# A change to a kernel

A Trainium2 kernel in raw Bass. Each change is traced through the code before it is run; then its result is given, and at the end why.

## The inputs

The reference program's inputs, by name, type and shape:

~~~text
L0_attn_X: float32 [8, 512, 128]
L0_attn_W_in: float32 [128, 4096]
L0_attn_b_in: float32 [4096]
L0_attn_W_out: float32 [1024, 128]
L0_attn_b_out: float32 [128]
L0_ffn_W1: float32 [8, 128, 512]
L0_ffn_b1: float32 [8, 512]
L0_ffn_W2: float32 [8, 512, 128]
L0_ffn_b2: float32 [8, 128]
L0_ffn_Wr: float32 [128, 8]
L0_ffn_br: float32 [8]
L1_attn_W_q: float32 [128, 128]
L1_attn_b_q: float32 [128]
L1_attn_W_k: float32 [128, 128]
L1_attn_b_k: float32 [128]
L1_attn_W_v: float32 [128, 128]
L1_attn_b_v: float32 [128]
L1_attn_W_o: float32 [128, 128]
L1_attn_b_o: float32 [128]
L1_ffn_w_router: float32 [128]
L1_ffn_w_block: float32 [128, 128]
~~~

## The kernel

This version passes the check below. Parts that the changes do not touch are left out, as marked.

~~~python
from contextlib import ExitStack
import numpy as np
import concourse.bass as bass
from concourse import mybir
ALU = mybir.AluOpType
ACT = mybir.ActivationFunctionType
AX = mybir.AxisListType
F32 = mybir.dt.float32
F32R = mybir.dt.float32r
P = 128
B, T, D = 8, 512, 128
NC = T // P
H0, E0 = 16, 64
PAIRS = H0 // 2
QUADS = H0 // 4
ATT_EPS = 1e-4
LN_EPS = 1e-5
NE, FF = 8, 512
NF = FF // P
# ... lines 20 to 23 left out
NQ = B * QUADS
HR = 6
def build(nc, a, out):
# ... lines 27 to 31 left out
    rwd = scratch("routing", (2, NE, T))
    with ExitStack() as ctx:
        def both(name, shape):
            return ctx.enter_context(nc.sbuf_tensor(name, shape, F32))
        ident = both("ident", [P, P])
        b1, b2 = both("b1", [P, NE * NF]), both("b2", [P, NE])
        wr, br, etri = both("wr", [P, NE]), both("br", [P, NE]), both("etri", [P, NE, NE])
        stats_f, mv_f = both("stats_f", [P, NC, 6]), both("mv_f", [P, NC, 2])
        std_f, rstd_f = both("std_f", [P, NC]), both("rstd_f", [P, NC])
        lg, pr = both("lg", [P, NC, NE]), both("pr", [P, NC, NE])
        m4, i4 = both("m4", [P, NC]), both("i4", [P, NC])
        gt, eq = both("gt", [P, NC, NE, NE]), both("eq", [P, NC, NE, NE])
        rank, rw = both("rank", [P, NC, NE]), both("rw", [P, NC, NE])
        holder = both("holder2", [P, 1])
        front = holder, b1, b2, wr, br, etri, stats_f, mv_f, std_f, rstd_f, lg, pr, m4, i4, gt, eq, rank, rw
        first = build_attention(nc, ctx, a, ident, x1, dsum, drec)
        build_rest(nc, ctx, a, ident, front, x1, rwd, out, first)
def product(nc, out, lhsT, rhs, start=True, stop=True):
# ... lines 50 to 55 stand in the diff
            return own.enter_context(nc.sbuf_tensor(name, shape, dt))
        def psum(name, shape):
            return own.enter_context(nc.psum_tensor(name, shape, F32))
        def sem(name):
            return ctx.enter_context(nc.semaphore(name))
        wqkg = [sb("wqkg_h", [P, PAIRS, 3, P], F32R), sb("wqkg_l", [P, PAIRS, 3, P], F32R)]
        wv = [sb("wv_h", [P, H0 * E0], F32R), sb("wv_l", [P, H0 * E0], F32R)]
        bv = sb("bv", [P, H0 * E0])
        xs = [sb("xh", [P, 2, T], F32R), sb("xl", [P, 2, T], F32R)]
        xa = sb("xa", [P, NC, D])
        query = sb("query", [P, 3, T])
        key = sb("key", [P, 3, T])
        sqq = sb("sqq", [P, 2, T])
# ... lines 69 to 85 left out
        wout = sb("wout", [P, PAIRS, D])
        bqkg = sb("bqkg", [P, PAIRS, 3])
        bout = sb("bout", [P, 1])
        ones = sb("ones", [P, 32])
        gT = sb("gT", [P, PAIRS, T])
        hT = sb("hT", [P, 2, 2, T])
        vt = sb("vt", [P, NC, H0 * E0])
        wsum = sb("wsum", [P, 4, T])
        srow = sb("srow", [P, T])
        ssum = sb("ssum", [P, 4 * T // P])
        srec = sb("srec", [P, 4 * T // P])
        oT = sb("oT", [P, T])
        xc = sb("xc", [P, NC, D])
        sc = psum("sc", [P, 2, 2, T])
        pj = psum("pj", [P, 3, T])
        av = psum("av", [P, T])
        s_w_in = sem("s_w_in")
# ... lines 103 to 109 stand in the diff
        s_xa = sem("s_xa")
        s_stats = sem("s_stats")
        s_mv = sem("s_mv")
        s_std = sem("s_std")
        s_rstd = sem("s_rstd")
        s_xn = sem("s_xn")
        s_xs = sem("s_xs")
        s_pj = sem("s_pj")
        s_pj_free = sem("s_pj_free")
        s_sq = sem("s_sq")
        s_row = sem("s_row")
        s_high = sem("s_high")
        s_sc = sem("s_sc")
        s_d2 = sem("s_d2")
        s_sqrt = sem("s_sqrt")
        s_ln = sem("s_ln")
        s_w = sem("s_w")
        s_added = sem("s_added")
        s_av = sem("s_av")
        s_gated = sem("s_gated")
        s_sum_out = sem("s_sum_out")
        s_sum_in = sem("s_sum_in")
        s_rec = sem("s_rec")
        s_rec_out = sem("s_rec_out")
        s_bc = sem("s_bc")
# ... lines 135 to 141 stand in the diff
        def bank_uses(j, k):
            names = []
            b, q = divmod(j, QUADS)
            if j + 1 < NQ:
                names += [("p", j + 1, i) for i in (((Q0, K0), (Q1, K1), (G0,), (G1,))[k])]
            if k == 0 and 0 <= j - 2 < NQ:
                names.append(("sum", j - 2))
            if k == 1 and q == 1 and b < B:
                names += [("v", b, n) for n in range(4, 8)]
            if k == 1 and 0 <= j - 3 < NQ:
                names.append(("out", j - 3))
            if k == 2 and q == 2 and b >= 1:
                names.append(("out_t", b - 1))
            if k == 2 and q == 2 and b + 1 < B:
                names += [("turn", b + 1, h) for h in range(2)]
            if k == 2 and j + 1 < NQ:
                names += [("q2", j + 1), ("k2", j + 1)]
            if k == 3 and q == 0 and b < B:
                names += [("v", b, n) for n in range(4)]
            return names
        use = {("turn", 0, 0): 0, ("turn", 0, 1): 1}
        for j in PERIODS:
            for k in range(SLOTS):
                for name in bank_uses(j, k):
                    use[name] = len(use)
        def weights_to_split():
            n, first = PAIRS * 3 * P, PAIRS * 3 * P // QUADS
# ... lines 169 to 176 stand in the diff
                sp.dma_start(tile[:, :, :], X[b]).then_inc(sem, 16)
            load_x(xa, 0, s_xa)
            sp.dma_start(ident[:, :], a["c_ident"]).then_inc(s_ident, 16)
            n = PAIRS * 3 * P
            staged = w[:, 1].rearrange("p u c t -> p (u c t)")
# ... lines 182 to 192 stand in the diff
            def normalizer(j):
                q = j % QUADS
                sp.wait_ge(s_pj_free, use["sum", j] + 1)
                sp.dma_start(dsum[q], srow[0:P:32, :]).then_inc(s_sum_out, 16)
                sp.wait_ge(s_sum_out, 16 * (j + 1))
                sp.dma_start(ssum[:, :], dsum[q].rearrange("u t -> (u t)").rearrange("(p k) -> p k", p=P)).then_inc(s_sum_in, 16)
                sp.wait_ge(s_rec, j + 1)
                sp.dma_start(drec[q].rearrange("r v t -> (r v t)").rearrange("(p k) -> p k", p=P), srec[:, :]).then_inc(s_rec_out, 16)
                sp.wait_ge(s_rec_out, 16 * (j + 1))
                for v in range(2):
                    sp.dma_start(hT[64 * v:64 * v + 64, j % 2, :, :],
                                 drec[q, :, v, :].partition_broadcast(64)).then_inc(s_bc, 16)
            def store_x1(b):
                sp.wait_ge(s_pj_free, use["out_t", b] + 1)
                sp.dma_start(x1[b], xc[:, :, :]).then_inc(s_x1_out, 16)
                sp.wait_ge(s_x1_out, 16 * (b + 1))
            for j in range(NQ - 3):
                normalizer(j)
                b, q = divmod(j, QUADS)
                if q == 0 and b >= 1:
                    store_x1(b - 1)
                    load_x(xc, b, s_xc)
                if q == 2 and b + 2 < B:
                    sp.wait_ge(s_pj, use["turn", b + 1, 1] + 1)
                    load_x(xa, b + 2, s_xa)
            return normalizer, store_x1
        def gpsimd(pool):
            nc.gpsimd.memset(ones[:, :], 1.0).then_inc(s_ones, 1)
            nc.gpsimd.memset(head[:, :, :], 0.0).then_inc(s_ones, 1)
# ... lines 222 to 227 stand in the diff
                if j >= 1:
                    pool.wait_ge(s_pj, use["q2", j - 1] + 1)
                nc.gpsimd.tensor_tensor(sqq[:, r, :], query[:, g % 3, :], query[:, g % 3, :], ALU.mult).then_inc(s_sq, 1)
                pool.wait_ge(s_pj_free, use["p", j, 3 * r + 1] + 1)
                if j >= 1:
                    pool.wait_ge(s_pj, use["k2", j - 1] + 1)
                nc.gpsimd.tensor_tensor(sqk[:, r, :], key[:, g % 3, :], key[:, g % 3, :], ALU.mult).then_inc(s_sq, 1)
            def add_chunks(j, u):
                n = 3 * (4 * j + u)
                pool.wait_ge(s_w, 4 * j + u + 1)
                if j >= 1:
                    pool.wait_ge(s_pj, use["sum", j - 1] + 1)
                nc.gpsimd.tensor_tensor(wsum[:, u, :], w[:, j % 2, u, 0, :], w[:, j % 2, u, 1, :], ALU.add).then_inc(s_added, 1)
# ... lines 241 to 249 left out
            for j in range(-1, NQ):
# ... lines 251 to 255 left out
                if j == -1:
                    for k, (source, hi, lo) in enumerate(weights_to_split()[1:]):
                        pool.wait_ge(s_rest_h, k + 1)
                        nc.gpsimd.tensor_tensor(lo, source, hi.bitcast(F32), ALU.subtract).then_inc(s_rest_l, 1)
# ... lines 260 to 263 left out
        def tensor(pe):
            def bank(name):
                n = use[name]
# ... lines 267 to 269 left out
            def turn(b):
                pe.wait_ge(s_xn, NC * (b + 1))
                for h in range(2):
                    n = bank(("turn", b, h))
                    for c in range(2 * h, 2 * h + 2):
                        m = nc.tensor.transpose(pj[:, n, c % 2 * P:(c % 2 + 1) * P], xa[:, c, :], ident[:, :])
                    m.then_inc(s_pj, 1)
            def values(b, n):
                c, h = divmod(n, 2)
                if n == 0 and b == 0:
                    pe.wait_ge(s_rest_l, 2)
                product(nc, pj[:, bank(("v", b, n)), :], [x[:, b % 2, c * P:(c + 1) * P] for x in xs],
                        [v[:, h * T:(h + 1) * T] for v in wv]).then_inc(s_pj, 1)
            def projection(j, i):
# ... lines 284 to 291 stand in the diff
                n = bank((name, j))
                pe.wait_ge(s_sq, 4 * j + 4)
                for u in range(4):
                    m = nc.tensor.matmul(pj[32 * u:32 * u + 32, n, :], head[:, u // 2, :], squares[:, u % 2, :],
                                         start=True, stop=True)
                m.then_inc(s_pj, 1)
# ... lines 298 to 303 stand in the diff
                    c = 2 * k % NC + i
                    if 8 * j + 2 * k >= 2:
                        pe.wait_ge(s_d2, 8 * j + 2 * k + i - 1)
                    for v in range(2):
                        nc.tensor.matmul(sc[:, i, v, :], krow[halves[v], j % 2, g % 2, c * P:(c + 1) * P],
                                         qrow[halves[v], j % 2, :], start=True, stop=False)
                for i in range(2):
                    c = 2 * k % NC + i
                    for v in range(2):
                        m = nc.tensor.matmul(sc[:, i, v, :], key[halves[v], g % 3, c * P:(c + 1) * P],
                                             query[halves[v], g % 3, :], start=False, stop=True)
                    m.then_inc(s_sc, 1)
            def weighted_values(j, r):
                g = 2 * (j % QUADS) + r
                pe.wait_ge(s_w, 4 * j + 2 * r + 2)
                if j % QUADS == 0 and r == 0:
                    pe.wait_ge(s_pj_free, use["v", j // QUADS, 7] + 1)
                if 2 * j + r >= 1:
                    pe.wait_ge(s_gated, 2 * j + r)
                for c in range(NC):
                    for v in range(2):
                        m = nc.tensor.matmul(av[64 * v:64 * v + 64, :], vt[:, c, (2 * g + v) * E0:(2 * g + v + 1) * E0],
                                             w[:, j % 2, 2 * r + v, c, :], start=(c == 0), stop=(c == NC - 1))
# ... lines 327 to 332 stand in the diff
                m.then_inc(s_pj, 1)
            def last_sums():
                n = bank(("sum", NQ - 1))
                pe.wait_ge(s_w, 4 * NQ)
                for c in range(NC):
                    for u in range(4):
                        m = nc.tensor.matmul(pj[32 * u:32 * u + 32, n, :], ones[:, :], w[:, (NQ - 1) % 2, u, c, :],
                                             start=(c == 0), stop=(c == NC - 1))
# ... lines 341 to 346 stand in the diff
                                         start=(r == 0), stop=(r == 1))
                m.then_inc(s_pj, 1)
            def turn_output(b):
                n = bank(("out_t", b))
                pe.wait_ge(s_pj_free, use["out", QUADS * b + QUADS - 1] + 1)
                for c in range(NC):
                    m = nc.tensor.transpose(pj[:, n, c * P:(c + 1) * P], oT[:, c * P:(c + 1) * P], ident[:, :])
                m.then_inc(s_pj, 1)
            def step(j, k):
                b, q = divmod(j, QUADS)
                if 0 <= j < NQ:
                    distances(j, k)
                if j + 1 < NQ:
                    for i in ((Q0, K0), (Q1, K1), (G0,), (G1,))[k]:
# ... lines 361 to 363 left out
                if k == 1 and q == 1 and b < B:
                    for n in range(4, 8):
                        values(b, n)
                if k == 1 and 0 <= j - 3 < NQ:
                    output(j - 3)
                if k == 2 and 0 <= j - 1 < NQ:
                    weighted_values(j - 1, 0)
                if k == 2 and q == 2 and b >= 1:
                    turn_output(b - 1)
                if k == 2 and q == 2 and b + 1 < B:
                    turn(b + 1)
                if k == 2 and j + 1 < NQ:
                    squared_lengths(j + 1, "q2", sqq)
                    squared_lengths(j + 1, "k2", sqk)
                if k == 3 and 0 <= j - 1 < NQ:
                    weighted_values(j - 1, 1)
                if k == 3 and q == 0 and b < B:
# ... lines 381 to 389 stand in the diff
                    step(j, k)
            return weighted_values, sums, last_sums, output, turn_output
        def vector(dve):
            def bank(name):
                n = use[name]
                dve.wait_ge(s_pj, n + 1)
                return n % 3
            def norm_stats(b):
                dve.wait_ge(s_xa, 16 * (b + 1))
                layernorm_stats(nc, dve, xa, 0, stats, mv, b, s_stats, s_mv, holder[:, :])
            def norm_apply(b):
                layernorm_apply(nc, dve, xa, 0, xa, mv, std[:, :], rstd[:, :], b, s_std, s_rstd, s_xn)
            def turned(b):
                for h in range(2):
                    n = bank(("turn", b, h))
                    half = slice(h * T // 2, (h + 1) * T // 2)
                    nc.vector.tensor_copy(xs[0][:, b % 2, half], pj[:, n, 0:T // 2]).then_inc(s_xs, 1)
                    dve.wait_ge(s_xs, 2 * b + h + 1)
                    nc.vector.tensor_tensor(xs[1][:, b % 2, half], pj[:, n, 0:T // 2], xs[0][:, b % 2, half].bitcast(F32),
# ... lines 409 to 414 stand in the diff
                q = j % QUADS
                r, part = divmod(i, 3)
                s = (2 * j + r) % 3
                source, bias = pj[:, bank(("p", j, i)), :], bqkg[:, 2 * q + r, part:part + 1]
                if part == 0:
                    nc.vector.tensor_scalar(query[:, s, :], source, bias, -2.0, ALU.add, ALU.mult).then_inc(s_pj_free, 1)
                elif part == 1:
                    nc.vector.tensor_scalar(key[:, s, :], source, bias, None, ALU.add).then_inc(s_pj_free, 1)
                else:
                    if j >= QUADS:
                        dve.wait_ge(s_hT, j - QUADS + 1)
                    nc.vector.tensor_scalar(gT[:, 2 * q + r, :], source, bias, None, ALU.add).then_inc(s_pj_free, 1)
            def row_factors():
                dve.wait_ge(s_ident, 16)
                nc.vector.tensor_reduce(row[:, :, :], ident[:, :].rearrange("p (v r k) -> p r k v", v=2, r=2)[:, :, 0:4, :],
                                        AX.X, ALU.add).then_inc(s_row, 1)
                dve.wait_ge(s_row, 1)
                nc.vector.tensor_tensor(row_one[:, :, :], row[:, :, 0:4:2], row[:, :, 1:4:2], ALU.subtract).then_inc(s_row, 1)
# ... lines 433 to 441 left out
            def high_rows(source, factor, one):
                nc.vector.tensor_scalar(high[:, :], source, factor, one, ALU.mult, ALU.add).then_inc(s_high, 1)
            def query_rows(j):
                if j >= 1:
                    dve.wait_ge(s_pj_free, use["k2", j - 1] + 1)
                source = pj[:, bank(("q2", j)), :]
                high_rows(source, both_any[:, 0:1], both_one[:, 1:2])
                dve.wait_ge(s_high, 4 * j + 1)
                if j >= 2:
                    dve.wait_ge(s_sc, 8 * (j - 1))
                nc.vector.scalar_tensor_tensor(qrow[:, j % 2, :], source, row_low[:, 0:1], high[:, :].bitcast(F32),
                                               ALU.mult, ALU.subtract).then_inc(s_pj_free, 1)
            def key_rows(j):
                dve.wait_ge(s_pj_free, use["q2", j] + 1)
                source = pj[:, bank(("k2", j)), :]
                for r in range(2):
                    if r == 1:
                        dve.wait_ge(s_high, 4 * j + 3)
                    high_rows(source, row_any[:, r, 1:2], row_one[:, r, 0:1])
                    dve.wait_ge(s_high, 4 * j + 2 * r + 2)
                    nc.vector.scalar_tensor_tensor(krow[:, j % 2, r, :], source, row[:, r, 3:4], high[:, :].bitcast(F32),
                                                   ALU.mult, ALU.subtract).then_inc((s_high, s_pj_free)[r], 1)
# ... lines 464 to 472 left out
            def weighted_values(j, r):
                g = 2 * (j % QUADS) + r
                dve.wait_ge(s_av, 2 * j + r + 1)
                dve.wait_ge(s_pj_free, use["p", j, 3 * r + 2] + 1)
                nc.vector.tensor_tensor(gT[:, g, :], av[:, :], gT[:, g, :], ALU.mult).then_inc(s_gated, 1)
            def sums(j):
                if j >= 1:
                    dve.wait_ge(s_sum_out, 16 * j)
                nc.vector.tensor_scalar(srow[:, :], pj[:, bank(("sum", j)), :], ATT_EPS, None, ALU.add).then_inc(s_pj_free, 1)
# ... lines 482 to 484 left out
            def output(j):
                n = bank(("out", j))
                if j % QUADS == 0:
                    nc.vector.tensor_scalar(oT[:, :], pj[:, n, :], bout[:, 0:1], None, ALU.add).then_inc(s_pj_free, 1)
                else:
                    dve.wait_ge(s_pj_free, use["out", j - 1] + 1)
                    nc.vector.tensor_tensor(oT[:, :], oT[:, :], pj[:, n, :], ALU.add).then_inc(s_pj_free, 1)
            def add_output(b):
                n = bank(("out_t", b))
                dve.wait_ge(s_xc, 16 * (b + 1))
                nc.vector.tensor_tensor(xc[:, :, :], xc[:, :, :], pj[:, n, :].rearrange("p (c d) -> p c d", c=NC),
                                        ALU.add).then_inc(s_pj_free, 1)
            def step(j, k):
# ... lines 498 to 502 left out
                if j + 1 < NQ:
                    for i in ((Q0, K0), (Q1, K1), (G0,), (G1,))[k]:
# ... lines 505 to 509 left out
                if k == 1 and q == 1 and b < B:
                    for n in range(4, 8):
                        values(b, n)
# ... lines 513 to 518 left out
                if k == 2 and q == 2 and b >= 1:
                    add_output(b - 1)
                if k == 2 and 0 <= j - 2 < NQ:
                    reciprocals(j - 2)
                if k == 2 and q == 2 and b + 1 < B:
                    turned(b + 1)
                if k == 2 and j + 1 < NQ:
                    query_rows(j + 1)
                if k == 3 and 0 <= j - 1 < NQ:
                    weighted_values(j - 1, 1)
                if k == 3 and q == 0 and b < B:
                    for n in range(4):
                        values(b, n)
# ... lines 532 to 544 stand in the diff
            return step, weighted_values, sums, reciprocals, output, add_output
        def scalar(act):
            def square_roots(j):
                for u in range(4):
                    r, v = divmod(u, 2)
                    act.wait_ge(s_d2, 8 * j + 4 * r + 4)
                    nc.scalar.activation(w[:, j % 2, u, :, :], w[:, j % 2, u, :, :], ACT.Sqrt).then_inc(s_sqrt, 1)
            def logarithm(j, u):
                act.wait_ge(s_sqrt, j * 4 + u + 1)
                nc.scalar.activation(w[:, j % 2, u, :, :], w[:, j % 2, u, :, :], ACT.Ln, bias=ATT_EPS).then_inc(s_ln, 1)
            def power(j, u):
                act.wait_ge(s_ln, j * 4 + u + 1)
                nc.scalar.activation(w[:, j % 2, u, :, :], w[:, j % 2, u, :, :], ACT.Exp, scale=-2.0).then_inc(s_w, 1)
            def weights(j):
                b, q = divmod(j, QUADS)
                square_roots(j)
                if q == 1 and b + 1 < B:
                    root(nc, act, std[:, :], mv, b + 1, s_mv, s_std)
                nc.scalar.preload_act_table_set("natural_log_exp_and_others")
                logarithm(j, 0)
                for u in range(4):
                    if u < 3:
# ... lines 567 to 575 stand in the diff
        signals = {"use": use, "pj": s_pj, "pj_free": s_pj_free, "d2": s_d2, "added": s_added, "gated": s_gated, "x1_out": s_x1_out}
        return sync, gpsimd, tensor, vector, scalar, signals
def layernorm_stats(nc, dve, x, b, stats, mv, n, s_stats, s_mv, holder):
    nc.vector.memset(holder, 0.0)
    for c in range(NC):
        nc.vector.bn_stats(stats[:, c, :], chunk(x, b, c)).then_inc(s_stats, 1)
    dve.wait_ge(s_stats, NC * (n + 1))
    nc.vector.memset(holder, 0.0)
    for c in range(NC):
        nc.vector.bn_aggr(mv[:, c, :], stats[:, c, :]).then_inc(s_mv, 1)
def layernorm_apply(nc, dve, x, b, xn, mv, std, rstd, n, s_std, s_rstd, s_xn):
    dve.wait_ge(s_std, n + 1)
    nc.vector.reciprocal(rstd, std).then_inc(s_rstd, 1)
    dve.wait_ge(s_rstd, n + 1)
    for c in range(NC):
        nc.vector.tensor_scalar(xn[:, c, :], chunk(x, b, c), mv[:, c, 0:1], rstd[:, c:c + 1],
                                ALU.subtract, ALU.mult).then_inc(s_xn, 1)
# ... lines 593 to 597 left out
def build_rest(nc, ctx, a, ident, front, x1, rwd, out, first):
    att_sync, att_gpsimd, att_tensor, att_vector, att_scalar, att = first
    use = att["use"]
    holder, b1, b2, wr, br, etri, stats_f, mv_f, std_f, rstd_f, lg, pr, m4, i4, gt, eq, rank, rw = front
    with ExitStack() as own:
# ... lines 603 to 606 left out
        w1 = sb("w1", [P, NE, FF])
        w2 = sb("w2", [P, NE * NF, D])
        hr = sb("hr", [P, HR, T])
        x_first = sb("x_first", [P, NC, D])
        rwT = sb("rwT", [NE, T])
        w1s = [sb("w1_h", [P, NE, FF], F32R), sb("w1_l", [P, NE, FF], F32R)]
# ... lines 613 to 615 left out
        ye = sb("ye", [P, T])
        rb0 = sb("rb0", [P, NE, T])
        yT = sb("yT", [P, T])
        x = sb("x", [P, B * NC, D])
        rb1 = sb("rb1", [P, NE, T])
# ... lines 621 to 650 left out
        w2s = [sb("w2_h", [P, NE * NF // 2, D], F32R), sb("w2_l", [P, NE * NF // 2, D], F32R)]
# ... lines 652 to 658 left out
        names = """w2s lo chain_l eps_dec in_x in_b2 in_rest_x in_last_x in_front in_tail ones2 w1s chain_f chain_t
                 stats_f mv_f std_f rstd_f xn_f turn_f xT_f logits exp rw rwT_ps rwT rwd rb xs z hr y ye ya yT_ps
                 stats_t mv_t std_t rstd_t xn_t turn_t xT_t qT_ps qT kv_ps kv kvm_ps kvm nd_ps o1 o1T_ps o1T y1_ps
                 score_col score_ps blk gel res out_dma""".split()
        S = {n: ctx.enter_context(nc.semaphore("r_" + n)) for n in names}
        in_w1 = [ctx.enter_context(nc.semaphore(f"s_in_w1_{e}")) for e in range(NE)]
        in_w2 = [ctx.enter_context(nc.semaphore(f"s_in_w2_{e}")) for e in range(NE)]
        NU = NE * NF
        AHEAD = 6
        front_loads = [
            (wr[:, :], a["Wr"]), (br[:, :], a["br"].partition_broadcast(P)),
            (etri[:, :, :], a["c_etri"]), (b1[:, :], a["b1"]),
        ]
        tail_loads = [
            (wq[:, :], a["W_q"]), (bq[:, :], a["b_q"].rearrange("(p o) -> p o", o=1)),
            (wkv[:, :], a["W_kv"]), (bkv[:, :], a["b_kv"].partition_broadcast(P)),
            (wo[:, :], a["W_o"]), (bo[:, :], a["b_o"].partition_broadcast(P)),
            (wrt[:, :], a["w_router"].partition_broadcast(P)), (wblk[:, :], a["w_block"]),
# ... lines 677 to 680 left out
        LATE = B - 2
# ... lines 682 to 685 left out
        def gel_of(t):
            return spare(0) if t == LATE else o1[:, :, :]
        def res_of(t):
            return spare(1) if t == LATE else prod[:, :, :]
        def score_row(t):
            return z[:, 0, :] if t == LATE else tb[:, 1, :]
        def block_bank(t):
            return z[:, 1, :] if t == LATE else tb[:, 0, :]
        def over(t, n):
            t = t[tuple(slice(None) for _ in t.shape)]
            return t.unsqueeze(len(t.shape)).to_broadcast(list(t.shape) + [n])
        def every(t, n):
            t = t[tuple(slice(None) for _ in t.shape)]
            return t.unsqueeze(1).to_broadcast([t.shape[0], n] + list(t.shape[1:]))
        def in_parts(n):
            return n >= NU and n % 2 == 1
# ... lines 702 to 706 left out
        def _(sp):
# ... lines 708 to 712 left out
            def spread_routing(f):
# ... lines 714 to 719 left out
                sp.dma_start(rb[f % 2][:, :, :], rwd[f % 2].partition_broadcast(P)).then_inc(S["rb"], 16)
# ... lines 721 to 723 left out
            sp.wait_ge(att["pj_free"], use["p", NQ - 1, 5] + 1)
# ... lines 725 to 729 left out
            load_experts(range(4, NE))
# ... lines 731 to 733 left out
            sp.wait_ge(att["pj"], use["sum", NQ - 1] + 1)
# ... lines 735 to 750 left out
        def _(pool):
# ... lines 752 to 757 left out
            for n in range(NU + 1, B * NU, 2):
                m = n // 2
                pool.wait_ge(S["hr"], n + 1)
                nc.gpsimd.tensor_tensor(hrs[1][:, m % (HR // 2), :], hr[:, n % HR, :],
                                        hrs[0][:, m % (HR // 2), :].bitcast(F32), ALU.subtract).then_inc(S["lo"], 1)
        @block.scalar
        def _(act):
            def root_f(f):
                root(nc, act, std_f[:, :], mv_f, f, S["mv_f"], S["std_f"])
            def turned_f(f):
                act.wait_ge(S["turn_f"], f + 1)
                nc.scalar.copy(xT_f[:, :], front_bank(f)).then_inc(S["xT_f"], 1)
# ... lines 770 to 772 left out
            def turned_routing(f):
# ... lines 774 to 776 left out
                nc.scalar.copy(rwT[:, :], front_bank(f)[0:NE, :]).then_inc(S["rwT"], 1)
            def root_t(t, n):
                root(nc, act, std_t[:, :], mv_t, 2 * t + n, S["mv_t"], S["std_t"])
            def turned_t(t, n):
                act.wait_ge(S["turn_t"], 2 * t + n + 1)
                nc.scalar.copy(xT_t[:, :], ta[:, :]).then_inc(S["xT_t"], 1)
# ... lines 783 to 785 left out
            def turned_o1(t):
                act.wait_ge(S["o1T_ps"], t + 1)
                nc.scalar.copy(o1T[:, :], ta[:, :]).then_inc(S["o1T"], 1)
            def gelu(t):
                act.wait_ge(S["blk"], t + 1)
                if t == LATE:
                    act.wait_ge(S["ye"], NE * (t + 1))
                nc.scalar.activation(gel_of(t), block_bank(t).rearrange(nat, c=NC), ACT.Gelu_apprx_tanh).then_inc(S["gel"], 1)
            def hidden(n):
                act.wait_ge(S["z"], n + 1)
                if in_parts(n):
                    if n == NU + 1:
                        act.wait_ge(att["x1_out"], 16 * B)
                    nc.scalar.activation(hrs[0][:, n // 2 % (HR // 2), :], z[:, n % 2, :], ACT.Relu,
                                         bias=b1[:, n % NU:n % NU + 1])
                nc.scalar.activation(hr[:, n % HR, :], z[:, n % 2, :], ACT.Relu, bias=b1[:, n % NU:n % NU + 1]).then_inc(S["hr"], 1)
            def step(b, k):
# ... lines 803 to 830 left out
                if b < B and b * NU + k >= AHEAD:
                    hidden(b * NU + k)
# ... lines 833 to 853 left out
            for b in range(B + 2):
                for k in range(NU):
                    step(b, k)
        @block.tensor
        def _(pe):
            def turn_f(f):
# ... lines 860 to 866 left out
                for c in range(NC):
                    m = nc.tensor.transpose(front_bank(f)[:, c * P:(c + 1) * P], xn_f[:, c, :], ident[:, :])
                m.then_inc(S["turn_f"], 1)
            def logits(f):
                pe.wait_ge(S["xT_f"], f + 1)
                for c in range(NC):
                    m = nc.tensor.matmul(front_bank(f)[:, c * NE:(c + 1) * NE], xT_f[:, c * P:(c + 1) * P], wr[:, :],
                                         start=(c == 0), stop=True, skip_group_check=True)
                m.then_inc(S["logits"], 1)
            def turn_routing(f):
                pe.wait_ge(S["rw"], f + 1)
                for c in range(NC):
                    m = nc.tensor.transpose(front_bank(f)[0:NE, c * P:(c + 1) * P], rw[:, c, :], ident[:, :])
                m.then_inc(S["rwT_ps"], 1)
            def turn_sum(t):
                pe.wait_ge(S["ya"], (NE - 1) * (t + 1))
                pe.wait_ge(S["rwT"], min(t + 2, B))
                for c in range(NC):
                    m = nc.tensor.transpose(fa[:, c * P:(c + 1) * P], yT[:, c * P:(c + 1) * P], ident[:, :])
                m.then_inc(S["yT_ps"], 1)
            def turn_t(t, n):
                pe.wait_ge(S["xn_t"], NC * (2 * t + n + 1))
                for c in range(NC):
                    m = nc.tensor.transpose(ta[:, c * P:(c + 1) * P], xn_of(t)[:, c, :], ident[:, :])
                m.then_inc(S["turn_t"], 1)
            def qkv(t):
                if t >= 1:
                    pe.wait_ge(S["chain_t"], N_T * t - (N_R if t > LATE else 0))
# ... lines 895 to 911 left out
                m.then_inc(S["nd_ps"], 1)
            def turn_o1(t):
                pe.wait_ge(S["o1"], t + 1)
                for c in range(NC):
                    m = nc.tensor.transpose(ta[:, c * P:(c + 1) * P], o1[:, c, :], ident[:, :])
                m.then_inc(S["o1T_ps"], 1)
            def linear_output(t):
                pe.wait_ge(S["o1T"], t + 1)
                for c in range(NC):
                    m = nc.tensor.matmul(tb[:, 0, c * P:(c + 1) * P], o1T[:, c * P:(c + 1) * P], wo[:, :],
                                         start=(c == 0), stop=True, skip_group_check=True)
                m.then_inc(S["y1_ps"], 1)
# ... lines 924 to 930 stand in the diff
            def processed(t):
                pe.wait_ge(S["xT_t"], 2 * t + 2)
                for c in range(NC):
                    m = nc.tensor.matmul(block_bank(t)[:, c * P:(c + 1) * P], xT_t[:, c * P:(c + 1) * P], wblk[:, :],
                                         start=(c == 0), stop=True, skip_group_check=True)
                m.then_inc(S["blk"], 1)
            def hidden(n):
                b, k = n // NU, n % NU
                if k == 0:
                    pe.wait_ge(S["xs"], 2 * b + 2)
                if n >= 2:
                    pe.wait_ge(S["hr"], n - 1)
# ... lines 943 to 946 left out
            def expert(n):
                b, k, g, i = n // NU, n % NU, n // NF, n % NF
                if i == 0 and g >= 2:
                    pe.wait_ge(S["ye"], g - 1)
                if b == 0 and i == 0:
                    pe.wait_ge(in_w2[g], 16)
                if n == NF:
                    pe.wait_ge(S["rwT"], 1)
                if n == NU + 1:
                    pe.wait_ge(S["w2s"], NE * NF)
                pe.wait_ge(S["hr"], n + 1)
                if in_parts(n):
                    pe.wait_ge(S["lo"], (n - NU) // 2 + 1)
                    m = product(nc, y[:, g % 2, :], [w[:, k // 2, :] for w in w2s],
                                [v[:, n // 2 % (HR // 2), :] for v in hrs], start=False, stop=(i == NF - 1))
                else:
# ... lines 963 to 993 stand in the diff
                    if k == 17:
                        logits(f)
                    if k == 24:
                        turn_routing(f)
                if (b, k) == (0, 1):
                    turn_routing(0)
                if (b, k) == (0, 2):
                    weighted_values(NQ - 1, 1)
                if (b, k) == (0, 3):
                    last_sums()
                if (b, k) == (0, 7):
                    output(NQ - 2)
                if (b, k) == (0, 16):
                    output(NQ - 1)
                if (b, k) == (0, 18):
                    turn_output(B - 1)
                if b < B:
                    n = b * NU + k
                    expert(n)
                    if n + AHEAD < B * NU:
                        hidden(n + AHEAD)
            weighted_values, sums, last_sums, output, turn_output = att_tensor(pe)
# ... lines 1016 to 1023 stand in the diff
                hidden(n)
            for b in range(B + 2):
                for k in range(NU):
                    step(b, k)
        @block.vector
        def _(dve):
            V = nc.vector
            place = {}
            def link(chain, ins):
                place[chain] = place.get(chain, 0) + 1
                ins.then_inc(S[chain], 1)
                dve.wait_ge(S[chain], place[chain])
            def front_stats(f):
# ... lines 1037 to 1040 left out
                source, i = (x, f) if f else (x_first, 0)
                layernorm_stats(nc, dve, source, i, stats_f, mv_f, f, S["stats_f"], S["mv_f"], holder[:, :])
            def front_norm(f):
                source, i = (x, f) if f else (x_first, 0)
                layernorm_apply(nc, dve, source, i, xn_f, mv_f, std_f[:, :], rstd_f[:, :], f, S["std_f"], S["rstd_f"], S["xn_f"])
# ... lines 1046 to 1049 left out
            def lr(t, ins):
                link("chain_l" if t == LATE else "chain_t", ins)
            def softmax_start(f):
                dve.wait_ge(S["logits"], f + 1)
                lf(f, V.tensor_tensor(lg[:, :, :], front_bank(f)[:, 0:NC * NE].rearrange("p (c e) -> p c e", c=NC),
                                      every(br, NC), ALU.add))
                lf(f, V.tensor_reduce(m4[:, :], lg[:, :, :], AX.X, ALU.max))
                lf(f, V.tensor_tensor(lg[:, :, :], lg[:, :, :], over(m4, NE), ALU.subtract))
            def softmax_end(f):
# ... lines 1059 to 1061 left out
                lf(f, V.tensor_tensor(pr[:, :, :], pr[:, :, :], over(i4, NE), ALU.mult))
            def expert_ranks(f):
                pj_ = pr[:, :, :].unsqueeze(2).to_broadcast([P, NC, NE, NE])
                pe_ = over(pr, NE)
# ... lines 1066 to 1069 left out
            def routing(f):
# ... lines 1071 to 1074 left out
                V.tensor_tensor(rw[:, :, :], rw[:, :, :], over(i4, NE), ALU.mult).then_inc(S["rw"], 1)
            def hand_over(f):
# ... lines 1077 to 1079 left out
                V.tensor_tensor(xs[1][:, f % 2, :], xT_f[:, :], xs[0][:, f % 2, :].bitcast(F32), ALU.subtract).then_inc(S["xs"], 1)
# ... lines 1081 to 1116 left out
            def token_scores(t):
                dve.wait_ge(S["xn_t"], NC * (2 * t + 2))
                if t >= 1:
                    dve.wait_ge(S["out_dma"], 16 * min(t, LATE))
# ... lines 1121 to 1143 left out
            def split_w1(e):
# ... lines 1145 to 1147 left out
                V.tensor_tensor(w1s[1][:, e, :], w1[:, e, :], w1s[0][:, e, :].bitcast(F32), ALU.subtract).then_inc(S["w1s"], 1)
            def split_w2(e):
                chunks = slice(NF // 2 * e, NF // 2 * (e + 1))
                source = w2[:, NF * e + 1:NF * (e + 1):2, :]
                V.tensor_copy(w2s[0][:, chunks, :], source).then_inc(S["w2s"], NF // 2)
                dve.wait_ge(S["w2s"], NF * e + NF // 2)
                V.tensor_tensor(w2s[1][:, chunks, :], source, w2s[0][:, chunks, :].bitcast(F32),
                                ALU.subtract).then_inc(S["w2s"], NF // 2)
            def weigh(g):
                b, e = g // NE, g % NE
# ... lines 1158 to 1162 left out
                elif g >= 2:
                    dve.wait_ge(S["ya"], (NE - 1) * b + e - 1)
                V.scalar_tensor_tensor(yT[:, :] if e == 0 else ye[:, :], y[:, g % 2, :], b2[:, e:e + 1],
                                       rb[b % 2][:, e, :], ALU.add, ALU.mult).then_inc(S["ye"], 1)
            def add_weighed(g):
                b, e = g // NE, g % NE
                if e:
                    dve.wait_ge(S["ye"], g + 1)
                    V.tensor_tensor(yT[:, :], yT[:, :], ye[:, :], ALU.add).then_inc(S["ya"], 1)
            def step(b, k):
                t, u, f = b - 1, b - 2, b + 1
                n = b * NU + k
                if k % NF == 1 and 0 <= n // NF - 2 < B * NE:
                    weigh(n // NF - 2)
                if k % NF == 2 and 0 <= n // NF - 2 < B * NE:
                    add_weighed(n // NF - 2)
                if 0 <= u < B and u != LATE:
# ... lines 1180 to 1185 left out
                if 0 <= t < B:
# ... lines 1187 to 1195 left out
                    if k == 11:
                        tail_norm(t, 0)
                        if u == LATE:
# ... lines 1199 to 1202 left out
                    if k == 19:
                        decayed_keys(t)
                        if u == LATE:
                            token_ranks(u, NC - 1)
                            kept(u)
                    if k == 21:
                        mask_heads(t)
                        if u == LATE:
# ... lines 1211 to 1237 left out
                if (b, k) == (0, 4):
                    weighted_values(NQ - 1, 1)
                    sums(NQ - 1)
                    for e in range(5, NE):
# ... lines 1242 to 1281 left out
            for b in range(B + 2):
                for k in range(NU):
                    step(b, k)
def constants():
# ... lines 1286 to 1292 left out
    e = np.arange(NE)
    etri = np.broadcast_to((e[None, :] < e[:, None]).astype(f), (P, NE, NE)).copy()
    j = np.arange((2 * NC - 1) * P) - (NC - 1) * P
    ttri = (j[None, :] < np.arange(P)[:, None]).astype(f)
    dec = np.exp(-np.arange(T, dtype=f) / f(T)).astype(f).reshape(NC, P).T.copy()
    return {"c_ident": np.eye(P, dtype=f), "c_nsel": nsel, "c_hmask": hmask, "c_etri": etri, "c_ttri": ttri, "c_dec": dec}
def kernel(**inputs):
# ... lines 1300 to 1302 left out
    win = i["L0_attn_W_in"].reshape(D, PAIRS, 2, 4, E0)
    bin_ = i["L0_attn_b_in"].reshape(PAIRS, 2, 4, E0)
    arrays = {
# ... lines 1306 to 1308 left out
        "W_v": win[:, :, :, 2].reshape(D, H0 * E0),
        "b_v": bin_[:, :, 2].reshape(H0 * E0),
        "W_out": i["L0_attn_W_out"], "b_out": i["L0_attn_b_out"],
        "W1": i["L0_ffn_W1"], "b1": i["L0_ffn_b1"].reshape(NE * NF, P).T,
# ... lines 1313 to 1327 left out
~~~

## The check

Each version is built for the chip and then run in the instruction-level simulator with its race detector on. The run must end, and the outputs must be finite and agree with the reference within bounds. A version can fail by a data race, a semaphore race, a deadlock, NaN or inf, wrong values, a read of memory that it has not written, or a refusal by the build. The simulator fills memory that was never written with NaN and refuses most reads of bytes that still belong to an earlier tile.

## Change 1, to the kernel above

~~~diff
--- before.py
+++ after.py
@@ -50,6 +50,9 @@
     for i, (u, v) in enumerate(((0, 0), (1, 0), (0, 1))):
         m = nc.tensor.matmul(out, lhsT[u], rhs[v], start=start and i == 0, stop=stop and i == 2)
     return m
+def fill(nc, bank, ident, n):
+    for i in range(n):
+        nc.tensor.matmul(bank[:, i % NC * P:(i % NC + 1) * P], ident[:, :], ident[:, :], start=True, stop=True)
 def build_attention(nc, ctx, a, ident, x1, dsum, drec):
     with ExitStack() as own:
         def sb(name, shape, dt=F32):
@@ -103,7 +106,9 @@
         s_rest_in = sem("s_rest_in")
         s_rest_h = sem("s_rest_h")
         s_rest_l = sem("s_rest_l")
+        s_wv_in = sem("s_wv_in")
         s_in = sem("s_in")
+        s_late_in = sem("s_late_in")
         s_ident = sem("s_ident")
         s_wsplit = sem("s_wsplit")
         s_ones = sem("s_ones")
@@ -135,7 +140,7 @@
         s_hT = sem("s_hT")
         s_xc = sem("s_xc")
         s_x1_out = sem("s_x1_out")
-        N_IN = 4
+        N_LATE = 3
         PERIODS = range(-1, NQ + 3)
         SLOTS = 4
         Q0, K0, G0, Q1, K1, G1 = range(6)
@@ -169,8 +174,9 @@
             staged = w[:, 1].rearrange("p u c t -> p (u c t)")
             qkg = [m[:, :, :, :].rearrange("p g i e -> p (g i e)") for m in wqkg]
             return ((staged[:, 0:first], qkg[0][:, 0:first], qkg[1][:, 0:first]),
-                    (staged[:, first:n], qkg[0][:, first:], qkg[1][:, first:]),
-                    (staged[:, n:n + H0 * E0], wv[0][:, :], wv[1][:, :]))
+                    (staged[:, first:2 * first], qkg[0][:, first:2 * first], qkg[1][:, first:2 * first]),
+                    (staged[:, n:n + H0 * E0], wv[0][:, :], wv[1][:, :]),
+                    (staged[:, 2 * first:n], qkg[0][:, 2 * first:], qkg[1][:, 2 * first:]))
         def sync(sp):
             X = a["X"].rearrange("(b c p) d -> b p c d", c=NC, p=P)
             def load_x(tile, b, sem):
@@ -182,11 +188,11 @@
             W = a["W_qkg"].rearrange("p g i e -> p (g i e)")
             sp.dma_start(staged[:, 0:n // QUADS], W[:, 0:n // QUADS]).then_inc(s_w_in, 16)
             sp.dma_start(bqkg[:, :, :], a["b_qkg"]).then_inc(s_in, 16)
-            sp.dma_start(bv[:, :], a["b_v"].partition_broadcast(P)).then_inc(s_in, 16)
-            sp.dma_start(wout[:, :, :], a["W_out"].rearrange("(g p) d -> p g d", p=P)).then_inc(s_in, 16)
-            sp.dma_start(bout[:, :], a["b_out"].rearrange("(p o) -> p o", o=1)).then_inc(s_in, 16)
             sp.dma_start(staged[:, n // QUADS:n], W[:, n // QUADS:]).then_inc(s_rest_in, 16)
-            sp.dma_start(staged[:, n:n + H0 * E0], a["W_v"]).then_inc(s_rest_in, 16)
+            sp.dma_start(staged[:, n:n + H0 * E0], a["W_v"]).then_inc(s_wv_in, 16)
+            sp.dma_start(bv[:, :], a["b_v"].partition_broadcast(P)).then_inc(s_late_in, 16)
+            sp.dma_start(wout[:, :, :], a["W_out"].rearrange("(g p) d -> p g d", p=P)).then_inc(s_late_in, 16)
+            sp.dma_start(bout[:, :], a["b_out"].rearrange("(p o) -> p o", o=1)).then_inc(s_late_in, 16)
             load_x(xc, 0, s_xc)
             sp.wait_ge(s_pj, use["turn", 0, 1] + 1)
             load_x(xa, 1, s_xa)
@@ -222,6 +228,10 @@
             pool.wait_ge(s_ones, 2)
             for v in range(2):
                 nc.gpsimd.memset(head[64 * v:64 * v + 64, v, :], 1.0).then_inc(s_ones, 1)
+            source, hi, lo = weights_to_split()[0]
+            pool.wait_ge(s_ones, 4)
+            pool.wait_ge(s_wsplit, 1)
+            nc.gpsimd.tensor_tensor(lo, source, hi.bitcast(F32), ALU.subtract).then_inc(s_wsplit, 1)
             def squares(j, r):
                 g = 2 * j + r
                 pool.wait_ge(s_pj_free, use["p", j, 3 * r] + 1)
@@ -284,8 +294,8 @@
                 b, q = divmod(j, QUADS)
                 if q == 0 and i == Q0:
                     pe.wait_ge(s_pj_free, use["turn", b, 1] + 1)
-                if j == 1 and i == Q0:
-                    pe.wait_ge(s_rest_l, 1)
+                if i == Q0 and j in (1, 2):
+                    pe.wait_ge(s_rest_l, 2 * j - 1)
                 product(nc, pj[:, bank(("p", j, i)), :], [m[:, 2 * q + i // 3, i % 3, :] for m in wqkg],
                         [x[:, b % 2, :] for x in xs]).then_inc(s_pj, 1)
             def squared_lengths(j, name, squares):
@@ -298,6 +308,8 @@
             def distances(j, k):
                 g = 2 * j + k // 2
                 if k == 0:
+                    pe.wait_ge(s_high, 4 * j + 3)
+                if k == 2:
                     pe.wait_ge(s_pj_free, use["k2", j] + 1)
                 halves = [slice(64 * v, 64 * v + 64) for v in range(2)]
                 for i in range(2):
@@ -327,6 +339,8 @@
                 m.then_inc(s_av, 1)
             def sums(j):
                 n = bank(("sum", j))
+                if j == NQ - 2:
+                    fill(nc, pj[:, n, :], ident, 10)
                 pe.wait_ge(s_added, 12 * (j + 1))
                 for u in range(4):
                     m = nc.tensor.matmul(pj[32 * u:32 * u + 32, n, :], ones[:, :], wsum[:, u, :], start=True, stop=True)
@@ -341,6 +355,10 @@
                 m.then_inc(s_pj, 1)
             def output(j):
                 n = bank(("out", j))
+                if j == 0:
+                    pe.wait_ge(s_late_in, 16 * N_LATE)
+                if j == NQ - 3:
+                    fill(nc, pj[:, n, :], ident, 4)
                 pe.wait_ge(s_hT, j + 1)
                 for r in range(2):
                     m = nc.tensor.matmul(pj[:, n, :], wout[:, 2 * (j % QUADS) + r, :], hT[:, j % 2, r, :],
@@ -381,9 +399,10 @@
                     for n in range(4):
                         values(b, n)
             pe.wait_ge(s_ident, 16)
+            fill(nc, pj[:, use["turn", 0, 0], :], ident, 12)
             turn(0)
+            fill(nc, pj[:, use["turn", 0, 1] + 1, :], ident, 5)
             pe.wait_ge(s_wsplit, 2)
-            pe.wait_ge(s_in, 16 * N_IN)
             pe.wait_ge(s_ones, 4)
             for j in range(-1, NQ):
                 for k in range(SLOTS):
@@ -409,6 +428,8 @@
                                             ALU.subtract).then_inc(s_pj_free, 1)
             def values(b, n):
                 c, h = divmod(n, 2)
+                if b == 0 and n == 0:
+                    dve.wait_ge(s_late_in, 16 * N_LATE)
                 cols = slice(h * T, (h + 1) * T)
                 nc.vector.tensor_tensor(vt[:, c, cols], pj[:, bank(("v", b, n)), :], bv[:, cols], ALU.add).then_inc(s_pj_free, 1)
             def projection(j, i):
@@ -532,13 +553,8 @@
             norm_stats(0)
             norm_apply(0)
             turned(0)
-            source, hi, lo = weights_to_split()[0]
-            dve.wait_ge(s_w_in, 16)
-            nc.vector.tensor_copy(hi, source).then_inc(s_wsplit, 1)
-            dve.wait_ge(s_wsplit, 1)
-            nc.vector.tensor_tensor(lo, source, hi.bitcast(F32), ALU.subtract).then_inc(s_wsplit, 1)
-            dve.wait_ge(s_in, 16 * N_IN)
             row_factors()
+            dve.wait_ge(s_in, 16)
             for j in range(-1, NQ - 1):
                 for k in range(SLOTS):
                     step(j, k)
@@ -567,9 +583,14 @@
                         logarithm(j, u + 1)
                     power(j, u)
             root(nc, act, std[:, :], mv, 0, s_mv, s_std)
-            act.wait_ge(s_rest_in, 32)
-            for source, hi, lo in weights_to_split()[1:]:
-                nc.scalar.copy(hi, source).then_inc(s_rest_h, 1)
+            (first, first_hi, _), (second, second_hi, _), (values, values_hi, _), (rest, rest_hi, _) = weights_to_split()
+            act.wait_ge(s_w_in, 16)
+            nc.scalar.copy(first_hi, first).then_inc(s_wsplit, 1)
+            act.wait_ge(s_rest_in, 16)
+            nc.scalar.copy(second_hi, second).then_inc(s_rest_h, 1)
+            act.wait_ge(s_wv_in, 16)
+            nc.scalar.copy(values_hi, values).then_inc(s_rest_h, 1)
+            nc.scalar.copy(rest_hi, rest).then_inc(s_rest_h, 1)
             for j in range(NQ - 1):
                 weights(j)
             return square_roots, logarithm, power
@@ -924,7 +945,7 @@
             def scores(t):
                 pe.wait_ge(S["score_col"], t + 1)
                 if t == LATE:
-                    pe.wait_ge(S["hr"], B * NU - 1)
+                    pe.wait_ge(S["hr"], B * NU)
                 for c in range(NC):
                     m = nc.tensor.transpose(score_row(t)[:, c * P:(c + 1) * P], score[:, c:c + 1].to_broadcast([P, P]), ident[:, :])
                 m.then_inc(S["score_ps"], 1)
@@ -963,31 +984,46 @@
                     m = nc.tensor.matmul(y[:, g % 2, :], w2[:, k, :], hr[:, n % HR, :], start=(i == 0), stop=(i == NF - 1))
                 if i == NF - 1:
                     m.then_inc(S["y"], 1)
+            def idle(t, n):
+                if t == B - 1:
+                    pe.wait_ge(S["ye"], NE * B - 1)
+                    fill(nc, y[:, 0, :], ident, n)
             def step(b, k):
                 t, u, f = b - 1, b - 2, b + 1
                 if 0 <= u < B:
                     if k == 0:
+                        if u == LATE:
+                            scores(u)
                         processed(u)
                 if 0 <= t < B:
                     if k == 3:
+                        idle(t, 4)
                         turn_sum(t)
+                        idle(t, 14)
                     if k == 10:
                         if t == 0:
                             pe.wait_ge(S["in_tail"], 16 * len(tail_loads))
                         turn_t(t, 0)
+                        idle(t, 2)
                     if k == 13:
                         qkv(t)
+                        idle(t, 3)
                     if k == 16:
                         keys_values(t)
+                        idle(t, 2)
                     if k == 18:
                         numerators(t)
+                        idle(t, 5)
                     if k == 20:
                         turn_o1(t)
+                        idle(t, 2)
                     if k == 23:
                         linear_output(t)
+                        idle(t, 15)
                     if k == 29:
                         turn_t(t, 1)
-                        scores(t)
+                        if t != LATE:
+                            scores(t)
                 if f < B:
                     if k == 14:
                         turn_f(f)
@@ -1016,8 +1052,10 @@
             sums(NQ - 2)
             output(NQ - 3)
             turn_f(0)
+            fill(nc, z[:, 0, :], ident, 3)
             pe.wait_ge(S["in_front"], 16 * len(front_loads))
             logits(0)
+            fill(nc, z[:, 0, :], ident, 4)
             for n in range(AHEAD):
                 if n == 2:
                     weighted_values(NQ - 1, 0)
~~~

### Trace

1. Hunks in order.
- `fill`: n transposing-size fp32 matmuls `ident.T @ ident` into a [P, 512] bank, 128 columns at `i % NC`, no increment.
- New semaphores `s_wv_in`, `s_late_in`; `N_IN = 4` becomes `N_LATE = 3`.
- `weights_to_split`: four pieces, order first, second, values, rest.
- sync: W_v on `s_wv_in`; bv, wout, bout on `s_late_in`.
- gpsimd: first `lo` subtraction moves here from vector.
- tensor: `projection` waits `s_rest_l` at j 1 and 2; `distances` splits its krow wait; fills in `sums`, `output`, prologue; `output(0)` waits `s_late_in`.
- vector: `values(0,0)` waits `s_late_in`; split block removed, `s_in` wait is 16.
- scalar: copies of four pieces.
- rest: `scores` LATE wait and place; `idle` fills into `y[:, 0]`; fills into `z[:, 0]` in the prologue.

2. Weight pieces. n = 8·3·128 = 3072, first = 768. Staged per partition in `w[:, 1]`: 4·4·512 = 8192 floats, if w has that shape; n + 1024 = 4096 fits. The pieces are 0:768, 768:1536, 3072:4096, 1536:3072. Pair indices: 768 covers two pairs of 384, so q = 0 uses piece 0, q = 1 piece 1, q = 2 and 3 piece 3. `projection(1)` waits `s_rest_l` 1, `projection(2)` waits 3, `values(0,0)` waits 2. Gpsimd enumerates `[1:]` in the same order with `s_rest_h` k+1 = 1, 2, 3. Scalar increments `s_rest_h` in order second, values, rest, so count 2 is values. Scalar's rest copy needs `s_rest_in` 16, already waited. j = 3 runs later on the tensor queue than j = 2. Closed by `pe.wait_ge(s_rest_l, 2 * j - 1)`.

3. Does anything overwrite the staging in `w[:, 1]` before the splits end? Distances of j = 1 go into `w[:, 1]` by vector's d2 step, whose lines are left out. It waits at least on `s_sc` from `distances(1, 0)`. Period j = 0 slot 0 issues `projection(1)`, which waits only `s_rest_l` 1. In period 0, slot 3, q = 0: `values(0, 0..3)` waits 2. `projection(2)` is issued in period j = 1, slot 0, after `distances(1, 0)` in `step`. So `distances(1,0)` may run, raising `s_sc`, before `s_rest_l` reaches 3. Vector could then write `w[:, 1, u, c]` for group 0 while gpsimd still reads `staged[:, 1536:3072]`, unless some line orders them. Before the change, the pieces counted on `s_rest_l` were two and `values` waited 2 in period 0, which covered all of them before `distances(1,0)`. Does another line order the third subtraction?

4. Gpsimd's program order: the splitting sits in `if j == -1`, inside the loop `for j in range(-1, NQ)`. So the third subtraction comes on the pool queue before any loop work for j ≥ 0. The squares for j + 1 = 0 may precede it (lines left out). `squares(1, r)` is on the pool in a later iteration, j = 0, so after the subtraction. `squared_lengths(1, ...)` waits `s_sq` 8, and `key_rows(1)` raises `s_high`, on which `distances(1, 0)` waits: `pe.wait_ge(s_high, 4 * j + 3)` = 7. So `distances(1)` follows `squares(1)` instructions. Does completion of a later Pool instruction imply completion of an earlier one? The GPSIMD page says each core takes N+1 after finishing its share of N and an instruction completes when all eight cores are done; ScalarE, VectorE and GpSimdE are strict FIFO. Every core's finish of a square therefore follows its share of the subtraction. Reads ordered; also `s_rest_l` is waited nowhere else needed. In the simulator, in-order completion on one engine's queue gives that order transitively. Scalar's read of `rest` precedes through `s_rest_h` 3. This closes, if squares(1) follow the split as the loop's placement shows.

5. First piece. Scalar: `act.wait_ge(s_w_in, 16)`, copy hi, `s_wsplit` 1. Pool waits 1, subtracts, `s_wsplit` 2. Tensor waits 2. Two incrementers on one semaphore, but the second follows the first by wait. Pool's `s_ones` wait 4: the increments are two memsets then two, total 4, all on pool. Closed by `pool.wait_ge(s_wsplit, 1)`. Pool reads SBUF only. The output `lo` is F32R and the subtraction writes it as vector did. Deadlock? Scalar's root(0) comes first, needing `s_mv` from vector's `norm_stats`, which has no dependency on the splits. Fine.

6. Removed waits. `bqkg` was covered by `s_in` 64; now one DMA on `s_in`, 16, waited by vector before the steps. `bv` first read in `values(0,0)` with `s_late_in` 48; `wout` by tensor in `output(0)`, 48; `bout` by vector in `output(0)`, after `values` on the same queue. All three DMAs must finish for 48, so partial counts do no harm. `s_rest_in` now gets one DMA, waited at 16. `holder` unaffected.
`row_factors()` runs before `s_in`; it waits `s_ident` itself and reads only ident.

7. `distances` waits. Slot 0: `s_high` ≥ 4j+3. The increments per j: `query_rows` high 1, `key_rows` r = 0 high 2, krow r = 0 scalar_tensor_tensor 3 (`s_high` chosen by index 0), r = 1 high 4. So 4j+3 means krow r = 0 done, in vector order. qrow precedes on vector: krow r = 0 comes after `dve.wait_ge(s_pj_free, use["q2", j] + 1)`, so qrow is ordered. Slot k reads `krow[..., g % 2]` with g = 2j + k//2, so k = 0, 1 use r = 0; k = 2, 3 r = 1, where `use["k2", j] + 1` is waited. The WAR on krow[j % 2] by key_rows(j+2) rests on the existing `s_sc` wait in `query_rows`. `key[..., g % 3]` and `query` for g come from `projection(j, ·)`, vector earlier than key_rows. sc banks are held by `s_d2`. Closed.

Bank use: the k2 pj bank still waits through `bank` for its own slot's free count, so the later wait does not loosen it.

8. Prologue fills. `fill(pj[:, use["turn",0,0], :], ident, 12)`: bank 0, nothing else there; `ident` waited. `turn(0)`'s h = 0 then overwrites bank 0, tensor queue in order. h = 1 in bank 1. `fill(pj[:, use["turn",0,1] + 1, :])` is bank 2, first used by name n = 2 later on the tensor queue. Vector reads banks 0 and 1 only meanwhile. n = 2 is `("p", 0, Q0)`, which comes from tensor, so in order. Closed; the indices lie in 0..2.

9. `sums(NQ-2)` fill: after `bank(("sum", j))`, whose left-out lines stand beside `n = use[name]` and match the vector's bank; it waits for the bank's free. The fill writes 128 partitions and 4 × 128 columns, then matmuls with `start=True` overwrite on each quadrant, whole 512 columns. `output(NQ-3)`: 4 fills with `stop=True`, then r = 0 `start`. Closed, since PSUM writes land in issue order.

10. z fills: `turn_f(0)` uses `front_bank(0)`, and logits(0) too. `fill(z[:, 0])` happens before `hidden(0)` writes z[:, 0]. Is z's memory aliased with attention's PSUM? Attention holds sc 4 banks, pj 3, av 1: eight banks, all in use. z must overlay some of them in build_rest. `hidden(n)` for n < AHEAD is called just afterwards, and n = 0 has only the `xs` wait printed (lines 943 to 946 left out). If z lies over sc, its last readers are vector's d2 work of j = NQ-1; after `sums(NQ-2)` tensor has issued `distances(NQ-1, 3)`, but vector's reads of sc must be done before the fill. The diff's last hunk begins at `sums(NQ - 2)`, and `turn_f`'s lines 860 to 866 are left out, which may hold waits such as on `att["d2"]`. `signals` exports `d2`, so a wait exists in the rest. Before the change, what did `hidden(0)` rely on? Its visible waits give `xs` ≥ 2, which comes from vector's `hand_over(0)`, on the vector queue after vector's d2 reads.

11. Does the fill precede that? `turn_f(0)` waits at least `xn_f` for its data, and `front_norm(0)` on vector may sit before the last d2 reads or after them. `front_bank(0)` itself must overlay an attention bank, and `turn_f` has seven left-out lines at its head. The tensor's `output(NQ-3)` waits `s_hT`, raised by vector's normalizer for j = NQ-3, and its `bank` waits `s_pj_free`. `sums(NQ-2)` waits `s_added` 12·(NQ-1), concerning weights of NQ-2. None of these reaches the last d2 of NQ-1 among the printed lines. If z's bank 0 is in sc, the last `s_d2` needed would be 8·NQ or that of slot i. The `f == 0` case of `turn_f` very likely carries an `att["d2"]` wait, since the sc banks are the first to fall free and front_bank must be one of them; a wait for 8·NQ would cover all of sc. The lines are left out and cannot decide it.

12. `idle`: t = B-1, `pe.wait_ge(S["ye"], NE * B - 1)` = 63. `weigh(g)` increments `ye` after reading `y[:, g % 2]`; g = 62 reads y[:, 0], giving 63. g = 63 reads y[:, 1], a different bank. So y[:, 0] is free, provided nothing else takes that bank. Period b = B: no `expert`. Vector's `weigh` at n = B·32 + 1 gives g = 62 and k = 5 gives g = 63. Tensor at k = 3 waits 63, met at vector k = 1: y of g = 62 finished at period B-1. No cycle. y[:, 0] against `fa`, `ta`, `tb`, `z`: eight banks are y 2, z 2, fa, ta, tb 2, which sums to eight if each is separate. `spare` and `rb` are SBUF. Closed on that count.

13. `scores` for LATE = 6: moved from t = 6 (b = 7, k = 29) to u = 6, b = 8, k = 0, with wait `hr` ≥ B·NU = 256. `score_row(LATE)` is z[:, 0]; `block_bank(LATE)` z[:, 1]. At b = 8, all hidden are issued; scalar's last `hidden` finishes n = 255. Scalar issues `hidden(b*NU + k)` for n ≥ AHEAD in step, or the first six elsewhere, so 256 is reached at b = 7, k = 31. Then `processed(6)` follows with z[:, 1] already free by 256; earlier the wait of 255 covered z[:, 0] only, and `processed` comes after on the tensor queue. Are consumers of `score_ps` for LATE before k = 0 of b = 8 on vector? Printed: `if u == LATE: token_ranks(u, NC - 1)` at k = 19 of b = 8, and a u == LATE action at k = 11; the consumers sit in period 8. Then `scores(7)` follows at b = 8, k = 29, so the count order 6, 7 stays. The `score_ps` wait on vector stays t + 1. Input `score` for t = 6 is made in b = 7, while t = 7's `token_scores` comes later in b = 8; vector's overwrite of `score` should follow `score_ps` 7, whose lines are left out. `ta` after `turn_t(7,0)` is unaffected.

If vector consumed `score_ps` of LATE within b = 7, a cycle would need scalar/vector work for `hidden`; the printed LATE branches under u point away from it. `S["chain_t"]` subtracts N_R for t > LATE, consistent with LATE ranks deferred.

14. Forecast: no printed line gives a fault. The riskiest new access is the fill into `z[:, 0]` before logits(0), resting on unseen waits in `turn_f`; next the staging read of `rest` closed by pool order ahead of `squares(1)`, with `pe.wait_ge(s_high, 4 * j + 3)` behind it. Should the first fail, a race on a PSUM bank would be met. A pass is forecast.

Verdict before the run: it passes the check (chance of passing: 70 in 100).

### Result

The version passed the check. It also gave the right result on a Trainium2 chip.

## Why change 1 passed

A near version failed with a data race:

~~~text
PsumBankConflict: PSUM bank conflict (core 0): DVE READ(z) and the earlier PE WRITE(z) both use PSUM bank 0, partitions 0-31, and nothing orders them: the earlier instruction is PE instruction #4519 and engine DVE is only synchronized with PE instructions through #4505.
Prior Instruction I-10074 :  PE Matmult out=[dt.float32@z_set+128:[[1024, 128], [1, 128]]] in=[dt.float32@ident_set:[[128, 128], [1, 128]], dt.float32@ident_set:[[128, 128], [1, 128]]] start_tensor_calc=True stop_tensor_calc=True tile_size=(128, 128) tile_position=(0, 0) 
[cut]
~~~

From that version to this one:

~~~diff
--- before.py
+++ after.py
@@ -987,5 +987,6 @@
             def idle(t, n):
                 if t == B - 1:
-                    fill(nc, z[:, 0, :], ident, n)
+                    pe.wait_ge(S["ye"], NE * B - 1)
+                    fill(nc, y[:, 0, :], ident, n)
             def step(b, k):
                 t, u, f = b - 1, b - 2, b + 1
~~~

The easiest place to break is the `idle` filler in the period where `t == B - 1`, that is b = 8. Its matmuls need a PSUM bank that no other engine still uses. `z[:, 0]` looks spent, since no `hidden` is issued any more. But `score_row(t)` returns `z[:, 0, :]` for LATE = 6, and this change issues `scores(6)` at b = 8, k = 0, so VectorE reads that bank during the period.

The near version filled `z[:, 0, :]`. Its message names a PE Matmult of ident by ident, written to `z_set+128` (the second 128-column block, as `fill` does for i = 1), and a later DVE READ(z) in bank 0 with nothing ordering them. DVE was synchronized only through PE #4505; the write is #4519. The reading instruction is cut; likely it reads the LATE scores.

Here the filler writes `y[:, 0, :]` after `pe.wait_ge(S["ye"], NE * B - 1)`. That is 63 increments, the 63rd from `weigh(62)`, the last reader of `y[:, 0]`; `weigh(63)` reads `y[:, 1]`. No printed `expert` runs at b = 8.

The message and the PSUM skill page both state the rule: two engines may not use one bank and quadrant unordered.

The trace in hindsight. The forecast was right. Step 12 decided it: 63 is the count after g = 62, and g = 63 is in the other bank. It did not ask about `z[:, 0]` in period 8, though step 13 noted that row holds the LATE scores; step 14 ranked the prologue fill as riskiest instead.

Step 11 is false in "`s_hT`, raised by vector's normalizer": `normalizer` is in `sync`, and its printed broadcast increments `s_bc`; the `s_hT` increment is left out.

Steps 9 to 11 rest on left-out lines, and "very likely carries an `att["d2"]` wait" is a guess; step 4 rests partly on unprinted pool lines, step 12 on undeclared bank shapes. The passing runs settle the prologue doubt as to outcome, not which line orders it.

To carry over. When filler matmuls are added to a PSUM bank that looks idle, list every alias of that bank and its last reader or writer on another engine in that period, then check that a wait covers it.
